# Cross-attention with residual, layer norm and a top-8 routed LoRA feed-forward

A Trainium2 kernel in raw Bass, and a series of changes to it. Each change is traced through the code, then its result is given.

The kernel runs 32 heads in eight groups of four over 1024 tokens, held as NT = 8 tiles; on PE the first and last groups are unrolled and the middle ones run in a hardware loop. Each operand of the weight products is split into a high part, written by ScalarE, and a low part, subtracted by VectorE, and PE sums three products of the parts in a PSUM bank. SP loads weights and biases, Pool adds masks and computes reciprocal deviations, ScalarE does the exponentials, and VectorE does the softmax sums and adds each pair of heads into `y`. After the groups, a layer norm and the LoRA feed-forward run tile by tile, with routing in two batches of four tiles. Every engine has its own program, and counting semaphores such as `wk_l`, `y_full`, `fw_lo` and `shift_made` order them.

## The inputs

The reference program's inputs, by name, type and shape:

~~~text
x: float32 [16, 64, 512]
ctx_4096: float32 [16, 64, 512]
fside_Bx32xSxS2_0: float32 [16, 32, 64, 64]
mask_BxSxS2_bk0: bool [16, 64, 64]
L0_xattn_Wq: float32 [512, 4096]
L0_xattn_Wk: float32 [512, 4096]
L0_xattn_Wv: float32 [512, 4096]
L0_xattn_Wo: float32 [4096, 512]
L0_ffn_base_W: float32 [512, 512]
L0_ffn_base_b: float32 [512]
L0_ffn_router_W: float32 [15, 512]
L0_ffn_router_b: float32 [15]
L0_ffn_A: float32 [8, 16, 512]
L0_ffn_B: float32 [8, 512, 16]
L0_ffn_expert_map: int32 [15]
~~~

## The kernel

This version passes the check below. Parts that the changes do not touch are left out, as marked.

~~~python
from contextlib import ExitStack
import concourse.bass as bass
from concourse import mybir
F32 = mybir.dt.float32
F32R = mybir.dt.float32r
U32 = mybir.dt.uint32
U8 = mybir.dt.uint8
I32 = mybir.dt.int32
ALU = mybir.AluOpType
ACT = mybir.ActivationFunctionType
AX = mybir.AxisListType
P = 128
B, S, D, H, DH = 16, 64, 512, 32, 128
T = B * S
NT = T // P
DC = D // P
HALF = T // 2
NH = T // HALF
GH = 4
G = H // GH
GD = GH * DH
NB = B // 2
E, R, NR = 8, 16, 15
ER = E * R
ARW = 256
SCALE = float(DH) ** -0.5
LORA_SCALE = 2.0
EPS = 1e-5
NEG = -1e30
OPENING = []
# ... lines 31 to 38 left out
TURNED = [step for step in OPENING if step[0] in ("ctx", "x")]
PROJECTED = [step for step in OPENING if step not in TURNED]
P0 = len(PROJECTED)
PG = GH * 2 * NH + NT
NFW = DC + DC // 2 + 1
NRB = NT // 2
RB = 11
def xattn_ffn(nc, x, ctx_in, bias_in, mask_in, Wq, Wk, Wv, Wo, base_W, base_b, router_W, router_b,
# ... lines 47 to 59 left out
    with ExitStack() as stack:
        def sb(name, shape, dt=F32):
            return stack.enter_context(nc.sbuf_tensor(name, shape, dt))
        def bank(name):
            return stack.enter_context(nc.psum_tensor(name, [P, 512], F32))
        def sem(name):
            return stack.enter_context(nc.semaphore(name))
# ... lines 67 to 173 left out
        block = stack.enter_context(nc.Block())
        def has_next(last, s, ahead):
            return not last or s + ahead < GH
        def turn_of(step):
            n = TURNED.index(step)
            return n, pTurn[(0 if step[0] == "ctx" else 2) + step[1] % 2]
        def ffn_weight(n, part):
            src = pW[n]
            if n < DC:
                return fw[part][:, n, :], src[:, :]
            if n < DC + DC // 2:
                c = 2 * (n - DC)
                return (ar[part][:, c:c + 2, 0:ER + NR],
                        src[:, :].rearrange("p (c n) -> p c n", c=2)[:, :, 0:ER + NR])
            return bt[part], src[:, :]
        @block.sync
        def _(sp):
            def load_q(h):
                sp.dma_start(wq_raw[:, :, :], wq_d[:, :, bass.ds(h * DH, DH)]).then_inc(ld_wq, 16)
            def load_k(h):
                sp.dma_start(wk_raw[:, :, :], wk_d[:, :, bass.ds(h * DH, DH)]).then_inc(ld_wk, 16)
            def load_bias(h):
                for f in range(2):
                    for i in range(2):
                        sp.dma_start(bias[64 * f:64 * f + 64, i::2, :],
                                     bias_d[f, i, bass.ds(h, 1)].rearrange("o q j k -> (o q) j k")
                                     ).then_inc(ld_bias, 16)
            def load_wo(pair):
                sp.dma_start(wo_raw[:, :, :], wo_d[:, bass.ds(2 * pair, 2), :]).then_inc(ld_wo, 16)
            def load_ctx(t):
                sp.dma_start(v[:, t, :], ctx_d[:, t, :]).then_inc(ld_ctx[t], 16)
            def load_x(t):
                sp.dma_start(y[:, t, :], x_d[:, t, :]).then_inc(ld_x[t], 16)
            def load_wv0(c):
                sp.dma_start(bw_raw[:, c, :], wv_d[c, :, 0:GD]).then_inc(ld_wv0[c], 16)
# ... lines 209 to 231 left out
            for h in (1, 2):
# ... lines 233 to 235 left out
                load_k(h)
            def group(g, last=False):
                for s in range(GH):
                    h = g * GH + s
                    if not last:
                        sp.wait_ge(wv_l, g * GH + (s + GH))
                        sp.dma_start(wv_raw[:, :], wv_d[s, :, bass.ds((g + 1) * GD, GD)]).then_inc(ld_wv, 16)
                    if has_next(last, s, 1):
                        sp.wait_ge(s_read, h + 1)
                        load_bias(h + 1)
                    if has_next(last, s, 3):
                        sp.wait_ge(wq_l, h + 3)
                        load_q(h + 3)
                    if s % 2 and has_next(last, s, 1):
                        pair = g * 2 + s // 2
                        sp.wait_ge(wo_l, pair + 1)
                        load_wo(pair + 1)
                    if has_next(last, s, 3):
                        sp.wait_ge(wk_l, h + 3)
                        load_k(h + 3)
                    if last and s == 0:
                        sp.dma_start(bw_raw[:, :, :], bw_d).then_inc(ld_ffn, 16)
                        sp.dma_start(a_raw[:, :], a_d).then_inc(ld_ffn, 16)
                        sp.dma_start(r_raw[:, :], router_W).then_inc(ld_ffn, 16)
                        for o in range(DC):
                            sp.dma_start(b_raw[:, o, :].rearrange("p (e r) -> p e r", e=E),
                                         b_d[:, o]).then_inc(ld_ffn, 16)
# ... lines 263 to 266 left out
            for t in range(NT):
                sp.wait_ge(out_made, t + 1)
                sp.dma_start(out_d[:, t, :], y[:, t, :]).then_inc(stored, 16)
            sp.wait_ge(stored, 16 * NT)
        @block.gpsimd
        def _(pool):
            nc.gpsimd.memset(ident[:, :], 0.0).then_inc(made0, 1)
            pool.wait_ge(made0, 1)
            nc.gpsimd.affine_select(out=ident[:, :], in_=ident[:, :], compare_op=ALU.not_equal, fill=1.0,
                                    base=0, pattern=[[-1, P]], channel_multiplier=1).then_inc(made, 1)
            nc.gpsimd.memset(mhalf[:, :], -0.5).then_inc(made0, 1)
            pool.wait_ge(made0, 2)
            def rstd_of(n):
                pool.wait_ge(ve_made, n + 1)
                nc.gpsimd.tensor_tensor(rstd[:, n % 2:n % 2 + 1], ve[:, n % 2:n % 2 + 1], mhalf[:, :],
                                        ALU.pow).then_inc(rstd_made, 1)
            rstd_of(0)
            nc.gpsimd.memset(pT[:, :, :], 0.0).then_inc(made, 1)
            for t in range(1, NT):
                rstd_of(t)
            def add_mask(h):
                pool.wait_ge(ld_bias, (h + 1) * 64)
                nc.gpsimd.tensor_tensor(bias[:, :, :], bias[:, :, :], madd[:, :, :], ALU.add).then_inc(bias_made, 1)
            pool.wait_ge(mask_made, 1)
            for s in range(GH):
                add_mask(s)
            with pool.Fori(1, G) as g:
                for s in range(GH):
                    add_mask(g * GH + s)
            pool.wait_ge(ld_small, 48)
            for t in range(NT):
                b = t % 2
                if t >= 2:
                    pool.wait_ge(xn2_made, t - 1)
                rstd_of(NT + t)
                pool.wait_ge(rstd_made, NT + t + 1)
                nc.gpsimd.tensor_scalar(shift[:, b:b + 1], mv[:, b, 0:1], rstd[:, b:b + 1], -1.0, ALU.mult,
                                        ALU.mult).then_inc(shift_made, 1)
            for t in range(NT):
                pool.wait_ge(xn2_made, t + 1)
                nc.gpsimd.tensor_tensor(y[:, t, :], y[:, t, :], bb[:, :], ALU.add).then_inc(yb_made, 1)
        @block.scalar
        def _(act):
            act.wait_ge(made0, 2)
            nc.scalar.activation(warm[:, :], mhalf[:, :], ACT.Exp).then_inc(warmed, 1)
            def copy_out(e, dst, src):
                act.wait_ge(proj_full, e + 1)
                nc.scalar.copy(dst, src).then_inc(proj_free, 1)
            def split_q(h):
                act.wait_ge(ld_wq, (h + 1) * 16)
                nc.scalar.copy(wq_hi[:, :, :], wq_raw[:, :, :]).then_inc(wq_h, 1)
            def split_k(h):
                act.wait_ge(ld_wk, (h + 1) * 16)
                nc.scalar.copy(wk_hi[:, :, :], wk_raw[:, :, :]).then_inc(wk_h, 1)
            def project_out(base, half, dst):
                e = base + half
                copy_out(e, dst[:, half % 2 * HALF:half % 2 * HALF + HALF], pP[half % 2][:, :])
            for step in OPENING:
# ... lines 325 to 336 left out
                dst = xT_hi if kind == "x" else cTh
                act.wait_ge(turned, n + 1)
                nc.scalar.copy(dst[:, :, i * P:(i + 1) * P], src[:, :].rearrange("p (c t) -> p c t", c=DC)
                               ).then_inc(turned_hi, 1)
                if step == ("ctx", 0):
                    for c in range(DC):
                        act.wait_ge(ld_wv0[c], 16)
                        nc.scalar.copy(wv_hi[:, c, :], bw_raw[:, c, :]).then_inc(wv_h, 1)
                if step == ("ctx", 4):
                    split_q(0)
                if step == ("ctx", 6):
                    split_k(0)
            def split_ffn(n):
                act.wait_ge(fw_full, n + 1)
                dst, src = ffn_weight(n, 0)
                if n == NFW - 1:
                    nc.scalar.mul(dst, src, LORA_SCALE).then_inc(fw_hi, 1)
                else:
                    nc.scalar.copy(dst, src).then_inc(fw_hi, 1)
            def group(g, last=False):
                for s in range(GH):
                    h = g * GH + s
                    base = g * PG + (P0 + 2 * NH * s)
                    act.wait_ge(sub_made, h + 1)
                    nc.scalar.activation(pr[:, :, :], sc[:, :, :], ACT.Exp).then_inc(exp_made, 1)
                    if has_next(last, s, 1):
                        project_out(base, 0, qT)
                        project_out(base, 1, qT)
                    act.wait_ge(t_full, h + 1)
                    nc.scalar.copy(pT[0:64, :, 0:64], pT_[0:64, :].rearrange("p (j q) -> p j q", q=64)
                                   ).then_inc(t_lower, 1)
                    if last and s == 1:
                        for n in range(2):
                            split_ffn(n)
                    if has_next(last, s, 2):
                        split_q(h + 2)
                    if not last:
                        act.wait_ge(ld_wv, g * 64 + 16 * (s + 1))
                        nc.scalar.copy(wv_hi[:, s, :], wv_raw[:, :]).then_inc(wv_h, 1)
                    if s % 2 and has_next(last, s, 1):
                        act.wait_ge(ld_wo, g * 32 + 16 * (s // 2 + 1))
                        nc.scalar.copy(wo_hi[:, :, :], wo_raw[:, :, :]).then_inc(wo_h, 1)
                    if has_next(last, s, 1):
                        project_out(base, 2, kT)
                        project_out(base, 3, kT)
                    if has_next(last, s, 2):
                        split_k(h + 2)
                    if last and s == 1:
                        for n in range(2, DC):
                            split_ffn(n)
                    if last and s == 2:
                        act.wait_ge(ld_wo, 16 * (H // 2))
                        for i in range(2):
                            ins = nc.scalar.copy(last_wo[0][i], wo_raw[:, i, :])
                        ins.then_inc(wo_h, 1)
                    if last and s == 3:
                        for n in range(DC, NFW):
                            split_ffn(n)
                    hi = last_oT[0] if last and s >= 2 else oT_hi
                    for i in range(NH):
                        act.wait_ge(o_full, h * 2 + (i + 1))
                        nc.scalar.copy(hi[:, s % 2, i * HALF:(i + 1) * HALF], pO[i][:, :]).then_inc(o_hi, 1)
                    if s == GH - 1 and not last:
                        for t in range(NT):
                            copy_out(g * PG + (P0 + GH * 2 * NH + t), v[:, t, :], pP[t % 2][:, :])
# ... lines 402 to 405 left out
            for i in range(NT + 1):
                if i < NT:
                    b = i % 2
                    act.wait_ge(shift_made, i + 1)
                    if i >= 2:
                        act.wait_ge(turned, 2 * NT + i - 1)
                    nc.scalar.activation(xn[:, b, :], y[:, i, :], ACT.Identity, scale=rstd[:, b:b + 1],
                                         bias=shift[:, b:b + 1]).then_inc(xn2_made, 1)
                if i >= 1:
                    t = i - 1
                    act.wait_ge(turned, 2 * NT + t + 1)
                    nc.scalar.copy(xT_hi[:, :, t * P:(t + 1) * P],
                                   pTurn[t % 2][:, :].rearrange("p (c t) -> p c t", c=DC)).then_inc(turned_hi, 1)
            for k in range(NT // NRB):
                act.wait_ge(lg_made, k + 1)
                tiles = slice(k * NRB, (k + 1) * NRB)
                nc.scalar.activation(ex[:, tiles, :], lg[:, tiles, :], ACT.Exp).then_inc(ex_made, 1)
            for t in range(NT):
                act.wait_ge(hwT_full, t + 1)
                nc.scalar.copy(hwT_hi[:, t % 2, :], pTurn[t % 2][:, 0:P]).then_inc(hwT_h, 1)
        @block.vector
        def _(dve):
            def lower(dst, src, hi, done):
                nc.vector.tensor_tensor(dst, src, hi.bitcast(F32), ALU.subtract).then_inc(done, 1)
            def split_q(h):
                dve.wait_ge(wq_h, h + 1)
                lower(wq_lo[:, :, :], wq_raw[:, :, :], wq_hi[:, :, :], wq_l)
            def split_k(h):
                dve.wait_ge(wk_h, h + 1)
                lower(wk_lo[:, :, :], wk_raw[:, :, :], wk_hi[:, :, :], wk_l)
            def stats(n, t):
                b = n % 2
                nc.vector.bn_stats(st[:, b, :], y[:, t, :]).then_inc(ln_step, 1)
                dve.wait_ge(ln_step, 2 * n + 1)
                nc.vector.bn_aggr(mv[:, b, :], st[:, b, :]).then_inc(ln_step, 1)
                dve.wait_ge(ln_step, 2 * n + 2)
                nc.vector.tensor_scalar(ve[:, b:b + 1], mv[:, b, 1:2], EPS, None, ALU.add).then_inc(ve_made, 1)
            def normalise(t):
                b = t % 2
                dve.wait_ge(rstd_made, t + 1)
                if t >= 2:
                    dve.wait_ge(turned, TURNED.index(("x", t - 2)) + 1)
                nc.vector.tensor_scalar(xn[:, b, :], y[:, t, :], mv[:, b, 0:1], rstd[:, b:b + 1],
                                        ALU.subtract, ALU.mult).then_inc(xn_made, 1)
            def prepare(t):
                dve.wait_ge(ld_x[t], 16)
                stats(t, t)
            for step in OPENING:
                kind, i = step
                if step in PROJECTED:
                    if kind == "v":
                        if i + 2 < NT:
                            prepare(i + 2)
                        if i + 1 < NT:
                            normalise(i + 1)
                    continue
# ... lines 462 to 477 left out
            dve.wait_ge(ld_mask, 64)
            nc.vector.tensor_scalar(madd[:, :, :], mask8[:, :, :], -NEG, NEG, ALU.mult, ALU.add).then_inc(mask_made, 1)
            nc.vector.tensor_reduce(some[:, :], mask8[:, :, :], AX.X, ALU.max).then_inc(msk, 1)
            dve.wait_ge(ld_small, 48)
            nc.vector.tensor_copy(mapf[:, :], mapi[:, :]).then_inc(msk, 1)
            dve.wait_ge(msk, 2)
            for e in range(E):
                nc.vector.tensor_scalar(onehot[:, e, :], mapf[:, :], float(e), None, ALU.is_equal).then_inc(sel_made, 1)
            split_k(1)
            split_q(1)
            def split_ffn(n):
                dve.wait_ge(fw_hi, n + 1)
                dst, src = ffn_weight(n, 1)
                hi, _ = ffn_weight(n, 0)
                if n == NFW - 1:
                    nc.vector.scalar_tensor_tensor(out=dst, in0=src, scalar=LORA_SCALE, in1=hi.bitcast(F32),
                                                   op0=ALU.mult, op1=ALU.subtract).then_inc(fw_lo, 1)
                else:
                    lower(dst, src, hi, fw_lo)
            last_pair = H // 2 - 1
            def add_tile(pair, t):
                dve.wait_ge(y_full, pair * NT + (t + 1))
                src = pL[t % 4] if isinstance(pair, int) and pair == last_pair else pY[t % 2]
                nc.vector.tensor_tensor(y[:, t, :], y[:, t, :], src[:, :], ALU.add).then_inc(y_added, 1)
            def group(g, first=False, last=False):
                for s in range(GH):
# ... lines 504 to 507 left out
                    nc.vector.scalar_tensor_tensor(out=sc[:, :, :], in0=pS[:, :].rearrange("p (b k) -> p b k", k=S),
                                                   scalar=SCALE, in1=bias[:, :, :], op0=ALU.mult,
                                                   op1=ALU.add).then_inc(s_read, 1)
                    dve.wait_ge(s_read, h + 1)
                    nc.vector.tensor_reduce(mx[:, :], sc[:, :, :], AX.X, ALU.max).then_inc(sm_step, 1)
# ... lines 513 to 519 left out
                    dve.wait_ge(exp_made, h + 1)
                    nc.vector.tensor_reduce(sm[:, :], pr[:, :, :], AX.X, ALU.add).then_inc(sm_step, 1)
                    dve.wait_ge(sm_step, step + 2)
                    nc.vector.reciprocal(rs[:, :], sm[:, :]).then_inc(sm_step, 1)
# ... lines 524 to 526 left out
                    nc.vector.tensor_tensor(pr[:, :, :], pr[:, :, :],
                                            rs[:, :].unsqueeze(2).to_broadcast([P, NB, S]),
                                            ALU.mult).then_inc(p_made, 1)
                    if last and s == 3:
                        for t in (6, 7):
                            add_tile(last_pair - 1, t)
                    dve.wait_ge(t_full, h + 1)
                    nc.vector.tensor_copy(pT[64:128, :, 64:128], pT_[64:128, :].rearrange("p (j q) -> p j q", q=64)
                                          ).then_inc(t_upper, 1)
                    if last and s == 1:
                        for n in range(2):
                            split_ffn(n)
                    if has_next(last, s, 2):
                        split_q(h + 2)
                    if not last:
                        dve.wait_ge(wv_h, g * GH + (GH + s + 1))
                        lower(wv_lo[:, s, :], wv_raw[:, :], wv_hi[:, s, :], wv_l)
                    if s % 2 and has_next(last, s, 1):
                        dve.wait_ge(wo_h, g * 2 + (s // 2 + 1))
                        lower(wo_lo[:, :, :], wo_raw[:, :, :], wo_hi[:, :, :], wo_l)
                    if has_next(last, s, 2):
                        split_k(h + 2)
                    if s % 2 == 0 and not (first and s == 0):
                        for t in range(4 if last and s == 2 else NT):
                            add_tile(g * 2 + (s // 2 - 1), t)
                    if last and s == 1:
                        for n in range(2, DC):
                            split_ffn(n)
                    if last and s == 2:
                        dve.wait_ge(wo_h, last_pair + 1)
                        for i in range(2):
                            ins = nc.vector.tensor_tensor(last_wo[1][i], wo_raw[:, i, :], last_wo[0][i].bitcast(F32),
                                                          ALU.subtract)
                        ins.then_inc(wo_l, 1)
                    if last and s == 3:
                        for n in range(DC, NFW):
                            split_ffn(n)
                    hi, lo = last_oT if last and s >= 2 else (oT_hi, oT_lo)
                    for i in range(NH):
# ... lines 566 to 576 left out
            def chain(ins, n):
                ins.then_inc(r_step, 1)
                dve.wait_ge(r_step, n + 1)
            def two(bank_):
                return bank_[:, :].rearrange("p (t n) -> p t n", t=2)
            def route(k):
                n = k * RB
                tiles = slice(k * NRB, (k + 1) * NRB)
                dve.wait_ge(g_full, (k + 1) * NRB)
                for i in (2 * k, 2 * k + 1):
                    ins = nc.vector.tensor_tensor(lg[:, 2 * i:2 * i + 2, :], two(pG[i])[:, :, ER:ER + NR],
                                                  rb[:, :].unsqueeze(1).to_broadcast([P, 2, NR]), ALU.add)
                    chain(ins, n + i - 2 * k)
                chain(nc.vector.tensor_reduce(lmax[:, tiles], lg[:, tiles, :], AX.X, ALU.max), n + 2)
                nc.vector.tensor_tensor(lg[:, tiles, :], lg[:, tiles, :],
                                        lmax[:, tiles].unsqueeze(2).to_broadcast([P, NRB, NR]), ALU.subtract
                                        ).then_inc(lg_made, 1)
                dve.wait_ge(ex_made, k + 1)
                chain(nc.vector.tensor_reduce(esum[:, tiles], ex[:, tiles, :], AX.X, ALU.add), n + 3)
                for t in range(k * NRB, (k + 1) * NRB):
                    ins = nc.vector.max(top[:, t, :], ex[:, t, :])
                chain(ins, n + 4)
                nc.vector.reciprocal(rsum[:, tiles], esum[:, tiles]).then_inc(r_step, 1)
                for t in range(k * NRB, (k + 1) * NRB):
                    ins = nc.vector.match_replace(left[:, t, :], top[:, t, :], ex[:, t, :], -1.0)
                chain(ins, n + 6)
                chain(nc.vector.scalar_tensor_tensor(out=kept[:, tiles, :], in0=left[:, tiles, :], scalar=0.0,
                                                     in1=ex[:, tiles, :], op0=ALU.is_lt, op1=ALU.mult), n + 7)
                chain(nc.vector.tensor_tensor(ew[:, :, :, :], onehot[:, :, :].unsqueeze(1).to_broadcast([P, NRB, E, NR]),
                                              kept[:, tiles, :].unsqueeze(2).to_broadcast([P, NRB, E, NR]),
                                              ALU.mult), n + 8)
                chain(nc.vector.tensor_reduce(we[:, tiles, :], ew[:, :, :, :], AX.X, ALU.add), n + 9)
                chain(nc.vector.tensor_tensor(wn[:, tiles, :], we[:, tiles, :],
                                              rsum[:, tiles].unsqueeze(2).to_broadcast([P, NRB, E]), ALU.mult), n + 10)
                for t in range(k * NRB, (k + 1) * NRB):
                    nc.vector.tensor_tensor(hw[:, t, :].rearrange("p (e r) -> p e r", e=E),
                                            two(pG[t // 2])[:, t % 2, 0:ER].rearrange("p (e r) -> p e r", e=E),
                                            wn[:, t, :].unsqueeze(2).to_broadcast([P, E, R]), ALU.mult
                                            ).then_inc(hw_made, 1)
            for t in range(NT + 2):
                if t < NT:
                    add_tile(last_pair, t)
                    dve.wait_ge(y_added, last_pair * NT + t + 1)
                    if t >= 2:
                        dve.wait_ge(shift_made, t - 1)
                    stats(NT + t, t)
                if t >= 2:
                    dve.wait_ge(turned_hi, 2 * NT + t - 1)
                    cols = slice((t - 2) * P, (t - 1) * P)
                    lower(xT_lo[:, :, cols], pTurn[t % 2][:, :].rearrange("p (c t) -> p c t", c=DC),
                          xT_hi[:, :, cols], turned_lo)
            for k in range(NT // NRB):
                route(k)
            for t in range(NT + 1):
                if t < NT:
                    dve.wait_ge(hwT_h, t + 1)
                    lower(hwT_lo[:, t % 2, :], pTurn[t % 2][:, 0:P], hwT_hi[:, t % 2, :], hwT_l)
                if t >= 1:
                    dve.wait_ge(f_full, t)
                    dve.wait_ge(yb_made, t)
                    nc.vector.tensor_tensor(y[:, t - 1, :], y[:, t - 1, :], pF[(t - 1) % 4][:, :], ALU.add
                                            ).then_inc(out_made, 1)
        @block.tensor
        def _(pe):
            def product(bank_, pairs, first=True, last=True):
                terms = [(a[i], b[j]) for a, b in pairs for i, j in ((0, 0), (1, 0), (0, 1))]
                for n, (a, b) in enumerate(terms):
                    mm = nc.tensor.matmul(bank_, a, b, start=first and n == 0, stop=last and n == len(terms) - 1)
                return mm
            def bank_free(e):
                if not isinstance(e, int) or e >= 2:
                    pe.wait_ge(proj_free, e - 1)
            def project(e, n, w, xt, half):
                bank_free(e)
                cols = slice(half * HALF, (half + 1) * HALF)
                product(pP[n][:, :], [((w[0][:, c, :], w[1][:, c, :]), (xt[0][:, c, cols], xt[1][:, c, cols]))
                                      for c in range(DC)]).then_inc(proj_full, 1)
            def v_tile(e, n, t, opening=False):
                bank_free(e)
                cols = slice(t * P, (t + 1) * P)
                for c in range(DC):
                    if opening:
                        pe.wait_ge(wv_l, c + 1)
                    mm = product(pP[n][:, :], [((cTh[:, c, cols], cTl[:, c, cols]), (wv_hi[:, c, :], wv_lo[:, c, :]))],
                                 first=c == 0, last=c == DC - 1)
                mm.then_inc(proj_full, 1)
            def turn(n, src, dst):
                for c in range(DC):
                    mm = nc.tensor.transpose(dst[:, c * P:(c + 1) * P], src[:, c * P:(c + 1) * P], ident[:, :])
                mm.then_inc(turned, 1)
            WQ, WK = (wq_hi, wq_lo), (wk_hi, wk_lo)
            XT, CT = (xT_hi, xT_lo), (cTh, cTl)
            pe.wait_ge(made, 1)
            for step in OPENING:
                kind, i = step
                if kind == "v":
                    pe.wait_ge(turned_lo, TURNED.index(("ctx", i)) + 1)
                    e = PROJECTED.index(step)
                    v_tile(e, e % 2, i, opening=i == 0)
                    continue
                if kind in ("q", "k"):
                    tile = ("x" if kind == "q" else "ctx", (i + 1) * (NT // 2) - 1)
                    pe.wait_ge(turned_lo, TURNED.index(tile) + 1)
                    pe.wait_ge(wq_l if kind == "q" else wk_l, 1)
                    e = PROJECTED.index(step)
                    project(e, e % 2, *((WQ, XT) if kind == "q" else (WK, CT)), i)
# ... lines 683 to 689 left out
                else:
                    pe.wait_ge(xn_made, i + 1)
                    turn(n, xn[:, i % 2, :], dst)
            last_pair = H // 2 - 1
            def wo_terms(pair, t, i):
                cols = slice(t * P, (t + 1) * P)
                if isinstance(pair, int) and pair == last_pair:
                    return ([o[:, i, cols] for o in last_oT], [w[i] for w in last_wo])
                return ((oT_hi[:, i, cols], oT_lo[:, i, cols]), (wo_hi[:, i, :], wo_lo[:, i, :]))
            def times_wo(pair, t, heads=(0, 1)):
                dst = pL[t % 4] if isinstance(pair, int) and pair == last_pair else pY[t % 2]
                mm = product(dst[:, :], [wo_terms(pair, t, i) for i in heads],
                             first=heads[0] == 0, last=heads[-1] == 1)
                if heads[-1] == 1:
                    mm.then_inc(y_full, 1)
            def pair_times_wo(pair, tiles, free_at_first=False):
                for t in tiles:
                    if not (free_at_first and t < 2):
                        pe.wait_ge(y_added, pair * NT + (t - 1))
                    times_wo(pair, t)
            def group(g, first=False, last=False):
                for s in range(GH):
                    h = g * GH + s
                    base = g * PG + (P0 + 2 * NH * s)
                    if s == 0:
                        pe.wait_ge(proj_free, P0 - 1 if first else g * PG + (P0 - NT))
                    else:
                        pe.wait_ge(proj_free, base)
                    for half in range(2):
                        for b in [b for b in range(B) if b // 2 % 2 == half]:
                            blk = 2 * (b // 4) + b % 2
                            mm = nc.tensor.matmul(pS[64 * half:64 * half + 64, blk * S:(blk + 1) * S],
                                                  qT[:, b * S:(b + 1) * S], kT[:, b * S:(b + 1) * S],
                                                  start=True, stop=True)
                    mm.then_inc(s_full, 1)
                    if has_next(last, s, 1):
                        pe.wait_ge(wq_l, h + 2)
                        for half in range(NH):
                            project(base + half, half, WQ, XT, half)
                    elif last:
                        pair_times_wo(last_pair - 1, range(4, NT))
                    pe.wait_ge(p_made, h + 1)
                    for j in range(NB // 2):
                        mm = nc.tensor.transpose(pT_[:, j * P:(j + 1) * P],
                                                 pr[:, 2 * j:2 * j + 2, :].rearrange("p a k -> p (a k)"), ident[:, :])
                    mm.then_inc(t_full, 1)
                    if last and s == 1:
                        pe.wait_ge(y_added, (last_pair - 1) * NT)
                        ffn_weights(0, 2)
                    if has_next(last, s, 1):
                        pe.wait_ge(wk_l, h + 2)
                        for half in range(NH):
                            project(base + (NH + half), half, WK, CT, half)
                    if s % 2 == 0 and not (first and s == 0):
                        pair = g * 2 + (s // 2 - 1)
                        pe.wait_ge(wo_l, pair + 1)
                        pe.wait_ge(o_lo, h * 2)
                        pair_times_wo(pair, range(4 if last and s == 2 else NT), first and s == 2)
                    if last and s == 1:
                        ffn_weights(2, DC)
                    if last and s == 3:
                        ffn_weights(DC, NFW)
                    pe.wait_ge(t_lower, h + 1)
                    pe.wait_ge(t_upper, h + 1)
                    if not (first and s == 0):
                        pe.wait_ge(o_lo, h * 2)
                    if s == 0:
                        pe.wait_ge(proj_free, g * PG + P0)
                        if first:
                            pe.wait_ge(made, 2)
                    for i in range(NH):
                        for q in range(NT // 2):
                            t = i * (NT // 2) + q
                            mm = nc.tensor.matmul(pO[i][:, q * P:(q + 1) * P], v[:, t, s * DH:(s + 1) * DH],
                                                  pT[:, t, :], start=True, stop=True)
                        mm.then_inc(o_full, 1)
                    if s == GH - 1 and not last:
                        pe.wait_ge(wv_l, g * GH + 2 * GH)
                        for t in range(NT):
                            v_tile(g * PG + (P0 + GH * 2 * NH + t), t % 2, t)
            def ffn_weights(begin, end):
                pe.wait_ge(ld_ffn, 16 * (3 + DC))
                for n in range(begin, end):
                    dst = pW[n]
                    if n in (2, 3):
                        pe.wait_ge(fw_lo, n - 1)
                    elif n >= DC:
                        pe.wait_ge(proj_free, P0 + (G - 1) * PG + 3 * 2 * NH)
                    if n < DC:
                        for o in range(DC):
                            mm = nc.tensor.transpose(dst[:, o * P:(o + 1) * P], bw_raw[:, o, n * P:(n + 1) * P],
                                                     ident[:, :])
                    elif n < NFW - 1:
                        for i in range(2):
                            c = 2 * (n - DC) + i
                            nc.tensor.transpose(dst[:, i * ARW:i * ARW + ER], a_raw[:, c * P:(c + 1) * P],
                                                ident[:, :])
                            mm = nc.tensor.transpose(dst[:, i * ARW + ER:i * ARW + ER + NR],
                                                     r_raw[:, c * P:(c + 1) * P], ident[0:NR, 0:NR])
                    else:
                        for o in range(DC):
                            mm = nc.tensor.transpose(dst[:, o * P:(o + 1) * P], b_raw[:, o, :], ident[:, :])
                    mm.then_inc(fw_full, 1)
            group(0, first=True)
            with pe.Fori(1, G - 1) as g:
                group(g)
            group(G - 1, last=True)
            def turn_last(t):
                pe.wait_ge(xn2_made, t + 1)
                if t >= 2:
                    pe.wait_ge(turned_lo, 2 * NT + t - 1)
                turn(2 * NT + t, xn[:, t % 2, :], pTurn[t % 2])
            def xt_parts(t):
                cols = slice(t * P, (t + 1) * P)
                return [(xT_hi[:, c, cols], xT_lo[:, c, cols]) for c in range(DC)]
            def h_and_logits(t):
                pe.wait_ge(turned_lo, 2 * NT + t + 1)
                if t == 0:
                    pe.wait_ge(fw_lo, NFW)
                    pe.wait_ge(sel_made, E + 1)
                product(pG[t // 2][:, t % 2 * ARW:(t % 2 + 1) * ARW],
                        [(xt, (ar[0][:, c, :], ar[1][:, c, :])) for c, xt in enumerate(xt_parts(t))]
                        ).then_inc(g_full, 1)
            def base(t):
                if t >= 4:
                    pe.wait_ge(out_made, t - 3)
                elif t >= 2:
                    pe.wait_ge(hw_made, NRB)
                product(pF[t % 4][:, :], [(xt, (fw[0][:, c, :], fw[1][:, c, :])) for c, xt in enumerate(xt_parts(t))],
                        last=False)
            def turn_hw(t):
                pe.wait_ge(hw_made, t + 1)
                if t >= 2:
                    pe.wait_ge(hwT_l, t - 1)
                nc.tensor.transpose(pTurn[t % 2][:, 0:P], hw[:, t, :], ident[:, :]).then_inc(hwT_full, 1)
            def lora(t):
                pe.wait_ge(hwT_l, t + 1)
                product(pF[t % 4][:, :], [((hwT_hi[:, t % 2, :], hwT_lo[:, t % 2, :]), bt)], first=False
                        ).then_inc(f_full, 1)
            pe.wait_ge(wo_l, last_pair + 1)
            pe.wait_ge(y_added, last_pair * NT)
            for t in range(4):
                if t == 2:
                    pe.wait_ge(fw_lo, NFW)
                times_wo(last_pair, t, heads=(0,))
            pe.wait_ge(o_lo, 2 * H)
            for t in range(4):
                times_wo(last_pair, t, heads=(1,))
            for i in range(4, NT + 5):
                if i < NT:
                    pe.wait_ge(y_added, last_pair * NT + (i - 3))
                    times_wo(last_pair, i)
                if 4 <= i < NT + 4:
                    turn_last(i - 4)
                if i >= 5:
                    h_and_logits(i - 5)
                    if i == NT:
                        pe.wait_ge(y_added, (last_pair + 1) * NT)
            for i in range(NT + 2):
                if i < NT:
                    base(i)
                if i == 1:
                    turn_hw(0)
                    turn_hw(1)
                if i >= 2:
                    lora(i - 2)
                    if i < NT:
                        turn_hw(i)
_INS = ["x", "ctx_4096", "fside_Bx32xSxS2_0", "mask_BxSxS2_bk0", "L0_xattn_Wq", "L0_xattn_Wk", "L0_xattn_Wv",
        "L0_xattn_Wo", "L0_ffn_base_W", "L0_ffn_base_b", "L0_ffn_router_W", "L0_ffn_router_b", "L0_ffn_A",
        "L0_ffn_B", "L0_ffn_expert_map"]
def kernel(**inputs):
    import numpy as _np
    import concourse.bacc as _bacc
    from concourse import mybir as _mybir
    from concourse.bass_utils import run_bass_kernel_spmd as _run
    nc = _bacc.Bacc("TRN2", target_bir_lowering=False, num_devices=1)
    arrays, args = {}, []
    for name in _INS:
        a = _np.ascontiguousarray(inputs[name])
        arrays[f"in_{name}"] = a
        args.append(nc.dram_tensor(f"in_{name}", a.shape, _mybir.dt.from_np(a.dtype), kind="ExternalInput").ap())
    out = nc.dram_tensor("out_0", (B, S, D), _mybir.dt.float32, kind="ExternalOutput").ap()
# ... lines 873 to 876 left out
~~~

## The check

Each version is built for the chip and then run in the instruction-level simulator with its race detector on. The run must end, and the outputs must be finite and agree with the reference within bounds. A version can fail by a data race (a PSUM bank conflict among them), a semaphore race, a deadlock, NaN or inf, wrong values, a read of memory that it has not written, or a refusal by the build. The simulator fills memory that was never written with NaN and refuses most reads of bytes that still belong to an earlier tile.

## Change 1, to the kernel above

This one passes the check and is taken as given; some later changes start from it.

~~~diff
--- before.py
+++ after.py
@@ -433,13 +433,15 @@
             def split_k(h):
                 dve.wait_ge(wk_h, h + 1)
                 lower(wk_lo[:, :, :], wk_raw[:, :, :], wk_hi[:, :, :], wk_l)
-            def stats(n, t):
-                b = n % 2
-                nc.vector.bn_stats(st[:, b, :], y[:, t, :]).then_inc(ln_step, 1)
+            def sums(n, t):
+                nc.vector.bn_stats(st[:, n % 2, :], y[:, t, :]).then_inc(ln_step, 1)
+            def moments(n):
                 dve.wait_ge(ln_step, 2 * n + 1)
-                nc.vector.bn_aggr(mv[:, b, :], st[:, b, :]).then_inc(ln_step, 1)
+                nc.vector.bn_aggr(mv[:, n % 2, :], st[:, n % 2, :]).then_inc(ln_step, 1)
+            def add_eps(n):
                 dve.wait_ge(ln_step, 2 * n + 2)
-                nc.vector.tensor_scalar(ve[:, b:b + 1], mv[:, b, 1:2], EPS, None, ALU.add).then_inc(ve_made, 1)
+                nc.vector.tensor_scalar(ve[:, n % 2:n % 2 + 1], mv[:, n % 2, 1:2], EPS, None, ALU.add
+                                        ).then_inc(ve_made, 1)
             def normalise(t):
                 b = t % 2
                 dve.wait_ge(rstd_made, t + 1)
@@ -449,7 +451,9 @@
                                         ALU.subtract, ALU.mult).then_inc(xn_made, 1)
             def prepare(t):
                 dve.wait_ge(ld_x[t], 16)
-                stats(t, t)
+                sums(t, t)
+                moments(t)
+                add_eps(t)
             for step in OPENING:
                 kind, i = step
                 if step in PROJECTED:
@@ -544,11 +548,11 @@
                     if s % 2 and has_next(last, s, 1):
                         dve.wait_ge(wo_h, g * 2 + (s // 2 + 1))
                         lower(wo_lo[:, :, :], wo_raw[:, :, :], wo_hi[:, :, :], wo_l)
-                    if has_next(last, s, 2):
-                        split_k(h + 2)
                     if s % 2 == 0 and not (first and s == 0):
                         for t in range(4 if last and s == 2 else NT):
                             add_tile(g * 2 + (s // 2 - 1), t)
+                    if has_next(last, s, 2):
+                        split_k(h + 2)
                     if last and s == 1:
                         for n in range(2, DC):
                             split_ffn(n)
@@ -613,18 +617,23 @@
                                             two(pG[t // 2])[:, t % 2, 0:ER].rearrange("p (e r) -> p e r", e=E),
                                             wn[:, t, :].unsqueeze(2).to_broadcast([P, E, R]), ALU.mult
                                             ).then_inc(hw_made, 1)
+            add_tile(last_pair, 0)
             for t in range(NT + 2):
                 if t < NT:
-                    add_tile(last_pair, t)
                     dve.wait_ge(y_added, last_pair * NT + t + 1)
+                    sums(NT + t, t)
+                    if t + 1 < NT:
+                        add_tile(last_pair, t + 1)
                     if t >= 2:
                         dve.wait_ge(shift_made, t - 1)
-                    stats(NT + t, t)
+                    moments(NT + t)
                 if t >= 2:
                     dve.wait_ge(turned_hi, 2 * NT + t - 1)
                     cols = slice((t - 2) * P, (t - 1) * P)
                     lower(xT_lo[:, :, cols], pTurn[t % 2][:, :].rearrange("p (c t) -> p c t", c=DC),
                           xT_hi[:, :, cols], turned_lo)
+                if t < NT:
+                    add_eps(NT + t)
             for k in range(NT // NRB):
                 route(k)
             for t in range(NT + 1):
@@ -667,6 +676,8 @@
             WQ, WK = (wq_hi, wq_lo), (wk_hi, wk_lo)
             XT, CT = (xT_hi, xT_lo), (cTh, cTl)
             pe.wait_ge(made, 1)
+            for n in range(6):
+                nc.tensor.matmul(pP[0][:, 0:P], ident[:, :], ident[:, :], start=True, stop=True)
             for step in OPENING:
                 kind, i = step
                 if kind == "v":
~~~

## Change 2, to the kernel above

~~~diff
--- before.py
+++ after.py
@@ -307,6 +307,8 @@
                 nc.gpsimd.tensor_tensor(y[:, t, :], y[:, t, :], bb[:, :], ALU.add).then_inc(yb_made, 1)
         @block.scalar
         def _(act):
+            for t in range(NT):
+                act.dma_start(y[:, t, :], x_d[:, t, :]).then_inc(ld_x[t], 16)
             act.wait_ge(made0, 2)
             nc.scalar.activation(warm[:, :], mhalf[:, :], ACT.Exp).then_inc(warmed, 1)
             def copy_out(e, dst, src):
@@ -365,9 +367,6 @@
                     act.wait_ge(t_full, h + 1)
                     nc.scalar.copy(pT[0:64, :, 0:64], pT_[0:64, :].rearrange("p (j q) -> p j q", q=64)
                                    ).then_inc(t_lower, 1)
-                    if last and s == 1:
-                        for n in range(2):
-                            split_ffn(n)
                     if has_next(last, s, 2):
                         split_q(h + 2)
                     if not last:
@@ -382,7 +381,7 @@
                     if has_next(last, s, 2):
                         split_k(h + 2)
                     if last and s == 1:
-                        for n in range(2, DC):
+                        for n in range(DC):
                             split_ffn(n)
                     if last and s == 2:
                         act.wait_ge(ld_wo, 16 * (H // 2))
~~~

The change issues loads of `x_d` into `y` from the scalar queue at its start, and moves ScalarE's `split_ffn` for `n` 0 and 1 behind `split_k(h + 2)`. Two things are to be checked: whether ScalarE reaches `split_ffn(0)` without needing anything held up behind `fw_hi` or `fw_lo`, and whether no load still writes `y[:, t, :]` once `ld_x[t]` reaches 16.

At `last and s == 1`, where h = 29, ScalarE's `for n in range(DC):` stands behind the two K copies and `split_k(h + 2)`. PE's order there is `ffn_weights(0, 2)`, the two K projections, then `ffn_weights(2, DC)`, whose n = 2 waits for `fw_lo` 1. The K projections need `wk_l` 31, raised in VectorE's iteration of h = 28. The loads behind `split_q(31)` and `split_k(31)` need `wq_l` and `wk_l` 31, from that same iteration. ScalarE therefore reaches `split_ffn(0)` without `fw_hi` or `fw_lo`.

`load_x(t)` on SP writes `y[:, t, :]` and adds 16 to `ld_x[t]`, which serves `dve.wait_ge(ld_x[t], 16)` in `prepare`. The diff leaves SP's block alone, and ScalarE now starts a second DMA with the same destination and semaphore. Neither waits for the other.

The Trainium skill's page "DMA: Bandwidth & Descriptors" says each engine that a DMA uses, 16 for these 128-partition tiles, adds 1 as its share lands, and that two DMAs in flight on one semaphore can fill the count between them. Eight engines finishing both loads give 16 with the other half of the tile still being written. The two writes to `y` race.

Verdict: it fails with a data race.

Result: the version failed with a data race.

~~~text
RaceCondition: Single-core race (core 0)
WRITE(y) without proper synchronization with prior op WRITE(y) that updates ld_x0 to 16, but this WRITE only waited on ld_x0 >= 0. Both are SDMA packets (numbered per (queue, engine) ring, over the whole run, in the order their producers registered them): prior is packets on HWDGE queue of Activation (qActDynamicHW) engines 0,1,2,3,4,5,6,7,8,9,10,11,12,13,14,15 (#0 on engine 0); current is packets on HWDGE queue of SP (qSPDynamicHW) engines 0,1,2,3,4,5,6,7,8,9,10,11,12,13,14,15 (#6 on engine 0): different DMA queues, and nothing but a waited semaphore orders packets across queues. Remedy: wait [cut]
[cut]
~~~

## Change 3, on top of change 1

~~~diff
--- before.py
+++ after.py
@@ -781,8 +781,8 @@
             def ffn_weights(begin, end):
                 pe.wait_ge(ld_ffn, 16 * (3 + DC))
                 for n in range(begin, end):
-                    dst = pW[n]
-                    if n in (2, 3):
+                    dst = (pY if n < DC else pP)[n % 2]
+                    if n >= begin + 2:
                         pe.wait_ge(fw_lo, n - 1)
                     elif n >= DC:
                         pe.wait_ge(proj_free, P0 + (G - 1) * PG + 3 * 2 * NH)
@@ -806,7 +806,7 @@
                 group(g)
             group(G - 1, last=True)
             def turn_last(t):
-                pe.wait_ge(xn2_made, t + 1)
+                pe.wait_ge(xn_made, NT + t + 1)
                 if t >= 2:
                     pe.wait_ge(turned_lo, 2 * NT + t - 1)
                 turn(2 * NT + t, xn[:, t % 2, :], pTurn[t % 2])
@@ -822,11 +822,9 @@
                         [(xt, (ar[0][:, c, :], ar[1][:, c, :])) for c, xt in enumerate(xt_parts(t))]
                         ).then_inc(g_full, 1)
             def base(t):
-                if t >= 4:
-                    pe.wait_ge(out_made, t - 3)
-                elif t >= 2:
-                    pe.wait_ge(hw_made, NRB)
-                product(pF[t % 4][:, :], [(xt, (fw[0][:, c, :], fw[1][:, c, :])) for c, xt in enumerate(xt_parts(t))],
+                if t >= 3:
+                    pe.wait_ge(out_made, t - 2)
+                product(pF[t % 3][:, :], [(xt, (fw[0][:, c, :], fw[1][:, c, :])) for c, xt in enumerate(xt_parts(t))],
                         last=False)
             def turn_hw(t):
                 pe.wait_ge(hw_made, t + 1)
@@ -835,37 +833,33 @@
                 nc.tensor.transpose(pTurn[t % 2][:, 0:P], hw[:, t, :], ident[:, :]).then_inc(hwT_full, 1)
             def lora(t):
                 pe.wait_ge(hwT_l, t + 1)
-                product(pF[t % 4][:, :], [((hwT_hi[:, t % 2, :], hwT_lo[:, t % 2, :]), bt)], first=False
+                product(pF[t % 3][:, :], [((hwT_hi[:, t % 2, :], hwT_lo[:, t % 2, :]), bt)], first=False
                         ).then_inc(f_full, 1)
-            pe.wait_ge(wo_l, last_pair + 1)
-            pe.wait_ge(y_added, last_pair * NT)
-            for t in range(4):
-                if t == 2:
-                    pe.wait_ge(fw_lo, NFW)
+            for t in range(2):
+                pe.wait_ge(y_added, last_pair * NT + t - 1)
+                if t == 0:
+                    pe.wait_ge(wo_l, last_pair + 1)
                 times_wo(last_pair, t, heads=(0,))
             pe.wait_ge(o_lo, 2 * H)
-            for t in range(4):
+            for t in range(2):
                 times_wo(last_pair, t, heads=(1,))
-            for i in range(4, NT + 5):
+            for i in range(2, NT + 5):
                 if i < NT:
-                    pe.wait_ge(y_added, last_pair * NT + (i - 3))
-                    times_wo(last_pair, i)
-                if 4 <= i < NT + 4:
-                    turn_last(i - 4)
+                    pair_times_wo(last_pair, (i,))
+                if 3 <= i < NT + 3:
+                    turn_last(i - 3)
                 if i >= 5:
+                    if i == NT + 1:
+                        pe.wait_ge(y_added, (last_pair + 1) * NT)
                     h_and_logits(i - 5)
-                    if i == NT:
-                        pe.wait_ge(y_added, (last_pair + 1) * NT)
-            for i in range(NT + 2):
-                if i < NT:
-                    base(i)
-                if i == 1:
-                    turn_hw(0)
-                    turn_hw(1)
-                if i >= 2:
-                    lora(i - 2)
+            base(0)
+            for t in range(NT):
+                if t + 1 < NT:
+                    base(t + 1)
+                for i in ((0, 1) if t == 0 else (t + 1,)):
                     if i < NT:
                         turn_hw(i)
+                lora(t)
 _INS = ["x", "ctx_4096", "fside_Bx32xSxS2_0", "mask_BxSxS2_bk0", "L0_xattn_Wq", "L0_xattn_Wk", "L0_xattn_Wv",
         "L0_xattn_Wo", "L0_ffn_base_W", "L0_ffn_base_b", "L0_ffn_router_W", "L0_ffn_router_b", "L0_ffn_A",
         "L0_ffn_B", "L0_ffn_expert_map"]
~~~

The change makes PE place `ffn_weights` in `pY` and `pP`, rotate `pF` over three banks, make `turn_last` wait on `xn_made`, and reorder the last pair and final loops. Two things are to be checked: whether `xn_made` reaches the `NT + t + 1` that `turn_last` waits for, and whether the banks PE writes in `ffn_weights`, `base` and `lora` are those ScalarE and VectorE read.

VectorE's `normalise(t)` raises `xn_made`, once for each of the NT = 8 tiles of the opening. In the final layer norm's loop ScalarE writes `xn` and raises `xn2_made` instead. `turn_last(0)` now waits for `xn_made` 9, so PE would hang there. That is a second fault, since `turn_last` comes after `group(G - 1, last=True)` and the first is met inside that group.

At s = 1, h = 29, `ffn_weights(0, 2)` puts n = 0 in `pY[0]`. Both `split_ffn(0)` calls read `pW[0]`, which has to be that bank to hold the data. `ffn_weights(2, DC)` puts n = 2 in `pY[0]` again. The line `if n in (2, 3):` held it for `fw_lo` 1, VectorE's read of n = 0. Now `if n >= begin + 2:` compares 2 with 4, and `elif n >= DC:` fails too.

Between the two calls PE waits for `wk_l` 31, raised at h = 28, and for `proj_free` of the Q copies, all ahead of `split_ffn(0)`. PE's write and VectorE's read of `pY[0]` are unordered, which the Trainium skill's PSUM page calls a bank collision.

Verdict: it fails with a data race.

Result: the version failed with a data race.

~~~text
PsumBankConflict: PSUM bank conflict (core 0): PE WRITE(pY0) and the earlier DVE READ(pY0) both use PSUM bank 2, partitions 0-31, and nothing orders them: the earlier instruction is DVE instruction #578 and engine PE is only synchronized with DVE instructions through #576. Two engines may not access one 2048-byte PSUM bank within the same 32-partition quadrant at the same time, reads included and whether or not their bytes overlap (here partitions 0-127 on DVE and 0-127 on PE): the bank is one single-ported RAM per partition and the hardware does not arbitrate. On trn2 the NEFF runs to completion and NRT reports TRAINIUM_NC_ERROR_TYPE_PSUM_COLLISION (NRT_EXEC_COMPLETED_WITH_ERR, code 1004), a colliding read can return corrupted data and a colliding Activation or DVE write is mostly dropped; measured for every pairing of a PE write, an Activation read or write and a DVE read or write in one block, clean across quadrants and across banks. Order the two with a semaphore wait, or put them on different banks. (neuron-cc's scheduler fences such pairs, in a pass concourse does not run; Tile serializes the accesses to each PSUM bank.)
[cut]
~~~

## Change 4, on top of change 1

~~~diff
--- before.py
+++ after.py
@@ -537,9 +537,6 @@
                     dve.wait_ge(t_full, h + 1)
                     nc.vector.tensor_copy(pT[64:128, :, 64:128], pT_[64:128, :].rearrange("p (j q) -> p j q", q=64)
                                           ).then_inc(t_upper, 1)
-                    if last and s == 1:
-                        for n in range(2):
-                            split_ffn(n)
                     if has_next(last, s, 2):
                         split_q(h + 2)
                     if not last:
@@ -548,13 +545,13 @@
                     if s % 2 and has_next(last, s, 1):
                         dve.wait_ge(wo_h, g * 2 + (s // 2 + 1))
                         lower(wo_lo[:, :, :], wo_raw[:, :, :], wo_hi[:, :, :], wo_l)
+                    if has_next(last, s, 2):
+                        split_k(h + 2)
                     if s % 2 == 0 and not (first and s == 0):
                         for t in range(4 if last and s == 2 else NT):
                             add_tile(g * 2 + (s // 2 - 1), t)
-                    if has_next(last, s, 2):
-                        split_k(h + 2)
                     if last and s == 1:
-                        for n in range(2, DC):
+                        for n in range(DC):
                             split_ffn(n)
                     if last and s == 2:
                         dve.wait_ge(wo_h, last_pair + 1)
~~~

The change moves VectorE's `split_ffn` for `n` 0 and 1 to join the later ones, and puts `split_k(h + 2)` back ahead of the `add_tile` calls. Two things are to be checked: whether `split_q`, the `wo_lo` subtraction and `split_k` finish without needing work PE holds behind `fw_lo`, and whether `pW[0]` and `pW[1]` keep their transposes until the later `split_ffn` reads them.

At `last and s == 1`, where h = 29, PE issues `ffn_weights(0, 2)`, then two K projections behind `wk_l` 31, and only then `ffn_weights(2, DC)`, whose n = 2 waits for `fw_lo` 1. VectorE raised `wk_l` to 31 at h = 28. Its `split_q(31)` needs ScalarE's copy, which follows ScalarE's own `split_ffn(0)` and `split_ffn(1)`; those need `fw_full` 1 and 2, from `ffn_weights(0, 2)`. The `wo_lo` subtraction needs `wo_h` 15, whose load SP issued in the group before. `split_k(31)` needs ScalarE past `project_out(base, 3, kT)`, fed by the K projections. All of this precedes PE's `fw_lo` wait, so VectorE arrives at `split_ffn(0)`.

`pW[0]` and `pW[1]` are read there by VectorE, in the order n = 0 to 3, with `fw_hi` already at 2. PE writes n = 2 only after `fw_lo` 1 and n = 3 only after `fw_lo` 2, and each count arrives when the matching subtraction completes. The K projections in between write `pP[0]` and `pP[1]`. In the version it starts from, nothing ordered them against these same reads and it passed, so they are other banks. The transposes survive until read.

Verdict: it passes the check.

Result: the version passed the check.
